# A change to a kernel

A Trainium2 kernel in raw Bass. Each change is traced through the code before it is run; then its result is given, and at the end why.

## The inputs

The reference program's inputs, by name, type and shape:

~~~text
x: float32 [32, 128, 128]
ctx_1024: float32 [32, 128, 128]
mask_BxS2_bf1: bool [32, 128]
mask_BxS_ik0: int32 [32, 128]
L0_xattn_Wq: float32 [128, 128]
L0_xattn_bq: float32 [128]
L0_xattn_Wk: float32 [128, 128]
L0_xattn_bk: float32 [128]
L0_xattn_Wv: float32 [128, 128]
L0_xattn_bv: float32 [128]
L0_xattn_Wo: float32 [128, 128]
L0_xattn_bo: float32 [128]
L0_ffn_w_gate: float32 [128, 8]
L0_ffn_w1: float32 [8, 128, 512]
L0_ffn_w2: float32 [8, 512, 128]
L1_xattn_Wq: float32 [128, 1024]
L1_xattn_Wkv: float32 [128, 2048]
L1_xattn_Wout: float32 [1024, 128]
L1_xattn_bout: float32 [128]
L1_ffn_w1: float32 [128, 512]
L1_ffn_b1: float32 [512]
L1_ffn_w2: float32 [512, 128]
L1_ffn_b2: float32 [128]
~~~

## The kernel

This version passes the check below. Parts that the changes do not touch are left out, as marked.

~~~python
import concourse.bass as bass
from concourse import mybir
from contextlib import ExitStack
FP32 = mybir.dt.float32
FP32R = mybir.dt.float32r
BF16 = mybir.dt.bfloat16
U8 = mybir.dt.uint8
U32 = mybir.dt.uint32
I32 = mybir.dt.int32
ALU = mybir.AluOpType
ACT = mybir.ActivationFunctionType
AXX = mybir.AxisListType.X
NB = 32
P = 128
NH = 16
G = 4
NU = NH // G
DH0 = P // NH
DH1 = 64
INNER = NH * DH1
PAIRS = INNER // P
NE = 8
HC = 4
REPS = 4
TILE = 2 * P
REGION = NB * P + TILE
MAX_TILES = 2 * NB * P // TILE + NE
EPS = 1e-5
KEYS_A = 5
KEYS_AHEAD = 12
FILL0 = 1e8
FILL1 = 1e6
def bf16_parts(value):
    import numpy as np
    parts, rest = [], np.float32(value)
    for _ in range(3):
        bits = np.array([rest], np.float32).view(np.uint32)
        part = ((bits + 0x7FFF + ((bits >> 16) & 1)) & 0xFFFF0000).astype(np.uint32).view(np.float32)[0]
        parts.append(float(part))
        rest = np.float32(rest - part)
    return parts
def over_steps(engine, step, first, last, ahead, behind=2, between=None, every=3):
    loop_start = (behind + 1) // 2
    loop_end = (NB - 1 - ahead) // 2
    for n in range(first, 2 * loop_start):
        step(n, n % 2)
    cuts = list(range(loop_start, loop_end, every)) + [loop_end] if between else [loop_start, loop_end]
    for k, (low, high) in enumerate(zip(cuts, cuts[1:])):
        if between:
            between(k)
        with engine.Fori(low, high) as i:
            step(i * 2, 0)
            step(i * 2 + 1, 1)
    if between:
        between(len(cuts) - 1)
    for n in range(2 * loop_end, last + 1):
        step(n, n % 2)
def exists(m):
    return not isinstance(m, int) or 0 <= m < NB
def loads(m, p):
    return 8 * (m - p) + 16
def is_sequence(k, m):
    return isinstance(m, int) and m == k
def upto(m, each=1, item=0):
    count = each * m + item + 1
    return min(count, each * NB) if isinstance(m, int) else count
def is_first(n):
    return isinstance(n, int) and n == -1
def wait(engine, semaphore, value):
    if isinstance(value, int) and value <= 0:
        return
    engine.wait_ge(semaphore, value)
def build(nc, x, ctx_in, mask_keys, mask_queries, wq0, bq0, wk0, bk0, wv0, bv0, wo0, bo0,
          gate_w, moe_w1, moe_w2, wq1, wkv1, wout1, bout1, ffn_w1, ffn_b1, ffn_w2, ffn_b2, out, c_dram, xs, ys):
    ctx = ExitStack()
    with ctx:
        def sb(name, shape, dt=FP32):
            return ctx.enter_context(nc.sbuf_tensor(name, shape, dt))
        def sem(name):
            return ctx.enter_context(nc.semaphore(name))
        v_dram = nc.dram_tensor("second_layer_values", (NB, P, INNER), FP32, kind="Internal").ap()
        ctx.enter_context(nc.allow_non_contiguous_dma(reason="small bias and weight layouts"))
        bank = [ctx.enter_context(nc.psum_tensor(f"bank{i}", [P, 512], FP32)) for i in range(8)]
        S_BANK, T_BANK = bank[0:2], bank[2:4]
        Y_BANK = (bank[4], bank[5], bank[6], bank[4])
        M_BANK, M2_BANK = bank[7], bank[5]
        O_BANK = bank[4][:, 3 * P:4 * P]
        FILL_BANK = bank[6]
        ident = sb("ident", [P, P])
        ones3 = sb("ones3", [P, P], BF16)
        one1 = sb("one1", [1, 1])
        expo = sb("expo", [P, 1])
        iota_e = sb("iota_e", [P, NE])
        iota_t = sb("iota_t", [P, NB - 1])
        region = sb("region", [P, NE])
        upper = sb("upper", [P, P], BF16)
        onesb = sb("onesb", [P, P], BF16)
        zero = sb("zero", [P, P])
        X = sb("X", [P, NB, P])
        nat0 = sb("nat0", [P, 4, P])
        wqkT = sb("wqkT", [P, 2, P])
        wv0T = sb("wv0T", [P, P])
        wo0T = sb("wo0T", [P, P])
# ... lines 104 to 108 left out
        brow = sb("brow", [P, 2, P], BF16)
# ... lines 110 to 116 left out
        YT = sb("YT", [P, 2, NH, P])
        VZ = YT[:, :, 0:PAIRS, :].rearrange("p a k (m w) -> p a (k m) w", w=DH1)
# ... lines 119 to 132 left out
        XN = sb("XN", [P, 2, P])
        CX = sb("CX", [P, 2, P])
        XCT = sb("XCT", [P, 2, 2, P])
        QF = sb("QF", [P, 2, NU, P])
        HF = sb("HF", [P, 2, NU, P])
        QC, KC, PARTS = QF[:, 0, 0, :], QF[:, 1, 0, :], HF[:, 0, :, :]
        wide = sb("wide", [P, 2 * 2 * PAIRS, P])
        XK = wide[:, 0:2, :]
        V_OUT = wide[:, PAIRS:2 * PAIRS, :].rearrange("p k s -> p (k s)")
        V1 = wide[:, 0:2 * PAIRS, :].rearrange("p (a k) s -> p a (k s)", a=2).rearrange("p a (h d) -> p a h d", h=NH)
        OT = wide[:, 2 * PAIRS:, :].rearrange("p (a k) s -> p a k s", a=2)
        OT0 = sb("OT0", [P, 2, P])
        RTS = sb("RTS", [P, P])
        RB = sb("RB", [P, P])
# ... lines 147 to 149 left out
        PR = sb("PR", [P, NU, G * P])
        PTC = w1[:, 0:NU, :]
        PT0 = [YT[:, g // 2, PAIRS + 4 * (g % 2):PAIRS + 4 * (g % 2) + 4, :].rearrange("p j s -> p (j s)") for g in range(NU)]
        XND = sb("XND", [P, P])
        XDT = sb("XDT", [P, P])
        H = sb("H", [P, 2, HC, P])
# ... lines 156 to 177 left out
        XL, XT, YB = (PR[:, k, 0:TILE].rearrange("p (h s) -> p h s", h=2) for k in range(3))
        gidx = sb("gidx", [P, 2, 2], U32)
        with ExitStack() as first_layer:
            KBD = first_layer.enter_context(nc.sbuf_tensor("KBD", [P, 2, NU, G, P], FP32R))
            QS = first_layer.enter_context(nc.sbuf_tensor("QS", [P, 2, NU, P], FP32R))
        KEYS = sb("KEYS", [P, KEYS_A, PAIRS, P])
        GY = QF[:, 0, :, :].rearrange("p (a i) s -> p a i s", a=2)
        acc = QF[:, 1, 0:2, :]
        ld_bias, ld_mask, ld_w0, ld_w1, ld_ffn = (sem(s) for s in ("ld_bias", "ld_mask", "ld_w0", "ld_w1", "ld_ffn"))
        ld_bqk, ld_gate, ld_x0, ld_x1, ld_x2, ld_x3, ld_mk, ld_w2 = (
            sem(s) for s in ("ld_bqk", "ld_gate", "ld_x0", "ld_x1", "ld_x2", "ld_x3", "ld_mk", "ld_w2"))
        const_ready, pool_self, dve_self = (sem(s) for s in ("const_ready", "pool_self", "dve_self"))
        set_pe, set_copy, rows_moved, bd_zeroed = (sem(s) for s in ("set_pe", "set_copy", "rows_moved", "bd_zeroed"))
        rows_zeroed = sem("rows_zeroed")
        c_ready = sem("c_ready")
        wq_scaled, ld_kv = sem("wq_scaled"), sem("ld_kv")
        wo_strips, ld_zero = sem("wo_strips"), ld_bqk
        parts_ready, out_stored = sem("parts_ready"), [sem("out_stored0"), sem("out_stored1")]
        def wait_apart(engine, *counts):
            counts = [(s, v if isinstance(v, int) else engine.to_reg(v)) for s, v in counts]
            engine.wait_ge(const_ready, 1)
            for s, v in counts:
                wait(engine, s, v)
        def names(prefix, words):
            return {w: sem(f"{prefix}_{w}") for w in words.split()}
        common = "stat var veps rstd xn ctx0 ctx1 tr xct "
        a = names("a", common + "kq v0 qc qh ql kc kh kl kw qw vc qs bd s mx e rd rb t pt0 pt1 pv rt rts oN o x pj pjv vst")
        c = names("c", common + "bias sh v0 v1 y yc s mx e rd nm t pt0 pt1 pv oT o x")
        rt = names("rt", "stat var veps rstd xn kept tr xct lg lgc top8 topi tope hot chosen cnt place next picked slots "
                         "placed sc0 sc1 padded zeroed counts tiles final egap")
        b = names("b", "xl tr xt h0 h1 hr0 hr1 y0 y1 yc0 yc1 st")
        mix = names("mix", "idx g0 g1 first done")
        kg = names("kg", "k kc")
# ... lines 211 to 214 left out
        def norm_dve_stats(dve, s, prev_x, m, p):
            if prev_x is not None:
                wait(dve, prev_x, m + 1)
            nc.vector.bn_stats(stats[:, p, :], X[:, m, :]).then_inc(s["stat"], 1)
            wait_apart(dve, (s["stat"], m + 1), (s["rstd"], m - 1))
            nc.vector.bn_aggr(mv[:, p, :], stats[:, p, :]).then_inc(s["var"], 1)
        def norm_pool(pool, s, m, p):
            p = 2 if s is d or s is rt else p
            wait_apart(pool, (s["var"], m + 1))
            nc.gpsimd.tensor_scalar(veps[:, p, :], mv[:, p, 1:2], EPS, None, ALU.add).then_inc(s["veps"], 1)
            wait(pool, s["veps"], m + 1)
            wait(pool, s["xn"], m if s is d or s is rt else m - 1)
            nc.gpsimd.tensor_tensor(rstd[:, p, :], veps[:, p, :], expo[:], ALU.pow).then_inc(s["rstd"], 1)
        def norm_dve_apply(dve, s, m, p):
            wait(dve, s["rstd"], m + 1)
            wait(dve, s["tr"], m - 1)
            nc.vector.tensor_scalar(XN[:, p, :], X[:, m, :], mv[:, p, 0:1], rstd[:, p, :],
                                    ALU.subtract, ALU.mult).then_inc(s["xn"], 1)
        def norm_alone_stats(dve, s, prev, m):
            wait_apart(dve, (prev, m + 1))
            nc.vector.bn_stats(stats[:, 2, :], X[:, bass.ds(m, 1), :].rearrange("p o d -> p (o d)")).then_inc(s["stat"], 1)
            wait_apart(dve, (s["stat"], m + 1), (s["rstd"], m))
            nc.vector.bn_aggr(mv[:, 2, :], stats[:, 2, :]).then_inc(s["var"], 1)
        def norm_alone_apply(dve, s, m):
            wait(dve, s["rstd"], m + 1)
            wait(dve, s["tr"], m)
            if s is rt:
                wait(dve, s["kept"], m)
            nc.vector.tensor_scalar(XND[:], X[:, bass.ds(m, 1), :].rearrange("p o d -> p (o d)"), mv[:, 2, 0:1],
                                    rstd[:, 2, :], ALU.subtract, ALU.mult).then_inc(s["xn"], 1)
        def load_ctx(sp, s, m, p):
            wait(sp, s["tr"], m - 1)
            sp.dma_start(CX[:, p, :], ctx_in[m]).then_inc(s[f"ctx{p}"], 16)
        def zero_last_tile(engine, e):
            fill = engine.value_load(fill_row[0:1, e:e + 1], min_val=e * REGION, max_val=e * REGION + NB * P)
            engine.dma_start(xs[bass.ds(fill, TILE), :].rearrange("(k p) d -> p k d", p=P),
                             zero[:].unsqueeze(1).broadcast_to([P, 2, P])).then_inc(ld_zero if e == 0 else rt["zeroed"], 16)
        def scale_pool(pool, s, m, p, g):
            wait(pool, s["rd"], NU * m + g + 1)
            unit = PR[:, g, :].rearrange("p (j k) -> p j k", j=G)
            nc.gpsimd.tensor_tensor(unit, unit, rden[:, p, G * g:G * g + G].unsqueeze(2).broadcast_to([P, G, P]),
                                    ALU.mult).then_inc(s["nm"], 1)
        def diagonal(p):
            first = VZ[:, p, 0:1, 0:DH0]
            return bass.AP(first.tensor, first.offset, [first.ap[0], [2 * DH1 + DH0, PAIRS], [DH1, 2], [1, DH0]])
        CTX_A, CTX_B = (t[:].bitcast(FP32).rearrange("p (k d) -> p k d", d=P) for t in (mk3, mk_bc))
        CT = H[:].rearrange("p a c s -> p (a c) s")
        def early(m):
            return isinstance(m, int) and m < KEYS_AHEAD
        def key_slot(m):
            if m < KEYS_A:
                return KEYS[:, m, :, :]
            if m < 9:
                return w2[:, 2 * (m - 5):2 * (m - 5) + 2, :, :].rearrange("p e c d -> p (e c) d")
            if m < 11:
                return w1[:, 2 * (m - 7):2 * (m - 7) + 2, :].rearrange("p e (c d) -> p (e c) d", d=P)
            return mk_rows[:].bitcast(FP32)[:, 0:INNER].rearrange("p (c d) -> p c d", d=P)
        def spread(m_parity, operand):
            base = 2 * 4 * P * m_parity + 4 * P * operand
            return ys[base:base + 4 * P, :]
# ... lines 275 to 301 left out
            def late_loads(k):
                piece[0] = k
                if k == 0:
                    sp.dma_start(X[:, 26:, :], x_v[:, 26:, :]).then_inc(ld_x3, 16)
                if k == 2:
                    for i, src in enumerate((bout1, ffn_b2)):
                        sp.dma_start(out_bias[:, i, :], src.partition_broadcast(P)).then_inc(ld_ffn, 16)
                    sp.wait_ge(set_copy, 3)
                    sp.dma_start(CTX_A[:, 0:KEYS_A, :], ctx_in[0:KEYS_A].rearrange("b s d -> s b d")).then_inc(ld_kv, 16)
                    sp.dma_start(fb1[:], ffn_b1.rearrange("(c p) -> p c", p=P)).then_inc(ld_ffn, 16)
# ... lines 312 to 334 left out
            def move_bias_rows():
                sp.wait_ge(rows_zeroed, 1)
                sp.wait_ge(parts_ready, 1)
                for r in range(3):
                    sp.dma_start(brow[r:r + 1, :, :], brow_b[0:1, :, r, :]).then_inc(rows_moved, 16)
# ... lines 340 to 403 left out
            def step1(n, p):
                q = 1 - p
                if exists(n + 2) and not early(n + 2):
                    load_ctx(sp, c, n + 2, p)
                if exists(n):
                    wait(sp, c["pv"], NU * (n - 1))
                    sp.dma_start(V1[:, p, :, :].rearrange("p h d -> p (h d)"), v_dram[n]).then_inc(c[f"v{p}"], 16)
                if exists(n - 3):
                    wait(sp, d["x"], n - 2)
                    sp.dma_start(out[n - 3], acc[:, q, :]).then_inc(out_stored[q], 16)
# ... lines 414 to 417 left out
        def _(pool):
# ... lines 419 to 425 left out
            nc.gpsimd.affine_select(out=ident[:], in_=ident[:], compare_op=ALU.not_equal, fill=1.0, base=0,
                                    pattern=[[-1, P]], channel_multiplier=1).then_inc(const_ready, 1)
            nc.gpsimd.memset(ones3[:], 1.0)
            nc.gpsimd.memset(brow[:], 0.0).then_inc(rows_zeroed, 1)
            flat_kbd = KBD[:].rearrange("p a g j s -> p a (g j s)").bitcast(FP32)
            nc.gpsimd.memset(flat_kbd[:, 0, :], 0.0).then_inc(bd_zeroed, 1)
# ... lines 432 to 447 left out
            def keep_rows(m, p):
                if exists(m):
                    wait_apart(pool, (rt["xn"], m + 1), *([(rt[f"sc{p}"], 2 * loads(m - 2, p))] if exists(m - 2) else []))
                    nc.gpsimd.tensor_copy(XK[:, p, :], XND[:]).then_inc(rt["kept"], 1)
            def scatter_rows(m, p):
                if exists(m):
                    for k in range(2):
                        wait_apart(pool, (rt["placed"], m + 1), (rt["kept"], m + 1))
                        nc.gpsimd.indirect_dma_start(xs, bass.IndirectOffsetOnAxis(scat_idx[:, p, k:k + 1], 0), XK[:, p, :],
                                                     None).then_inc(rt[f"sc{p}"], 16)
            def step0(n, p):
                q = 1 - p
                if exists(n + 1):
# ... lines 461 to 470 left out
                    norm_pool(pool, a, n + 3, q)
                if exists(n + 2):
                    wait_apart(pool, (a["kh"], n + 3), (a["kw"], 16 * (n + 2)))
                    nc.gpsimd.tensor_tensor(PARTS[:, 1, :].bitcast(FP32R), KC, PARTS[:, 0, :], ALU.subtract).then_inc(a["kl"], 1)
                if isinstance(n, int):
                    late_constants(n)
                if not is_sequence(NB + 2, n):
                    keep_rows(n - 3, q)
                    scatter_rows(n - 4, p)
                else:
                    scatter_rows(n - 4, p)
                    keep_rows(n - 3, q)
            over_steps(pool, step0, -3, NB + 3, 3, 4)
            pool.wait_ge(rows_zeroed, 3)
            pool.wait_ge(rt["counts"], 1)
            for e in range(1, NE):
                zero_last_tile(pool, e)
            pool.wait_ge(rt["tiles"], 1)
            total = pool.value_load(tile_start[0:1, NE:NE + 1], min_val=NE, max_val=MAX_TILES)
            pool.wait_ge(rt["padded"], 8 * 16)
            with pool.Fori(0, total) as t:
                wait_apart(pool, (b["yc0"], t + 1), (b["yc1"], t + 1))
                pool.dma_start(ys[bass.ds(t * TILE, TILE), :].rearrange("(p h) d -> p h d", h=2), YB).then_inc(b["st"], 16)
            pool.wait_ge(rt["final"], 1)
            pool.wait_ge(ld_ffn, 27 * 16)
            wait_apart(pool, (b["st"], total * 16))
            def step1(n, p):
# ... lines 498 to 500 left out
                if exists(n - 3):
                    wait_apart(pool, (d["xn"], n - 2))
                    xrow = X[:, bass.ds(n - 3, 1), :].rearrange("p o d -> p (o d)")
                    nc.gpsimd.tensor_tensor(xrow, xrow, out_bias[:, 1, :], ALU.add).then_inc(d["bias"], 1)
                if exists(n + 3):
                    wait_apart(pool, (mix["done"], n + 2))
# ... lines 507 to 520 left out
                if exists(n + 1):
                    wait_apart(pool, (c["xn"], n + 2))
                    xrow = X[:, bass.ds(n + 1, 1), :].rearrange("p o d -> p (o d)")
                    nc.gpsimd.tensor_tensor(xrow, xrow, out_bias[:, 0, :], ALU.add).then_inc(c["bias"], 1)
            over_steps(pool, step1, -3, NB + 2, 3, KEYS_AHEAD)
        @block.scalar
        def _(act):
# ... lines 528 to 530 left out
            def read_xct(s, m, p, both, free_sem, free_count):
                M_BANK = M2_BANK if s is a else bank[7]
                act.wait_ge(s["tr"], m + 1)
                wait(act, free_sem, free_count)
                k = 2 if both else 1
                nc.scalar.activation(XCT[:, p, 0:k, :], M_BANK[:, 0:k * P].rearrange("p (k s) -> p k s", k=k),
                                     ACT.Copy).then_inc(s["xct"], 1)
            def exponentials(s, m, p, g):
                if s is a:
                    wait_apart(act, (s["mx"], NU * m + g + 1), (s["t"], NU * (m - 1) + g + 1))
                else:
                    act.wait_ge(s["mx"], NU * m + g + 1)
                for j in range(G):
                    h = G * g + j
                    scored = (S_BANK[g % 2] if s is a else PR[:, g, :])[:, j * P:(j + 1) * P]
                    last = nc.scalar.activation(PR[:, g, j * P:(j + 1) * P], scored, ACT.Exp,
                                                bias=nmx[:, p, h:h + 1], accum_out=den[:, p, h:h + 1])
                last.then_inc(s["e"], 1)
            def fill_rows(m, g):
                wait_apart(act, (c["s"], NU * m + g + 1), (c["t"], NU * (m - 1) + g + 1))
                nc.scalar.activation(PR[:, g, :], S_BANK[g % 2][:], ACT.Identity,
                                     bias=fill_q[:, bass.ds(m, 1)]).then_inc(c["sh"], 1)
            def read_PT(s, m, g):
                act.wait_ge(s["t"], NU * m + g + 1)
                wait(act, s["pv"], NU * (m - 1) + g + 1)
                nc.scalar.activation(PTC[:, g, :] if s is c else PT0[g], T_BANK[g % 2][:], ACT.Copy).then_inc(s["pt1"], 1)
            def read_v_half(m, half):
                act.wait_ge(a["pj"], 2 * m + half + 1)
                if half == 0:
                    wait_apart(act, (a["vst"], 16 * m))
                nc.scalar.activation(V_OUT[:, 512 * half:512 * half + 512], bank[6][:], ACT.Copy).then_inc(a["pjv"], 1)
            def step0(n, p):
                q = 1 - p
                if exists(n + 2):
# ... lines 565 to 575 left out
                if exists(n - 1):
                    act.wait_ge(a["rt"], n)
                    wait(act, a["oN"], n - 1)
                    nc.scalar.activation(RTS[:], M2_BANK[:, 2 * P:3 * P], ACT.Copy).then_inc(a["rts"], 1)
                if exists(n):
                    exponentials(a, n, p, 2)
                if exists(n + 2):
                    act.wait_ge(a["qc"], n + 3)
                    wait(act, a["qw"], 32 * (n + 2))
                    nc.scalar.activation(PARTS[:, 2, :].bitcast(FP32R), QC, ACT.Copy).then_inc(a["qh"], 1)
                if exists(n):
                    exponentials(a, n, p, 3)
                    read_PT(a, n, 1)
                if exists(n + 1):
                    act.wait_ge(a["v0"], n + 2)
                    wait(act, a["pv"], NU * (n))
                    nc.scalar.activation(diagonal(q), bank[4][:, 2 * P:3 * P].rearrange("p (k t d) -> p k t d", k=PAIRS, t=2),
                                         ACT.Copy).then_inc(a["vc"], 1)
            over_steps(act, step0, -3, NB + 3, 3, 4)
            def read_keys(m, half):
                act.wait_ge(kg["k"], 2 * m + half + 1)
                out = (bank[6], bank[1])[half] if m < KEYS_A else bank[half]
                nc.scalar.activation(key_slot(m)[:, 4 * half:4 * half + 4, :].rearrange("p c s -> p (c s)"), out[:],
                                     ACT.Copy).then_inc(kg["kc"], 1)
            def read_contexts(group, others, first_bank, fifth):
                act.wait_ge(set_pe, group + 3)
                nc.scalar.activation(CT[:, 0:4, :].rearrange("p c s -> p (c s)"), first_bank[:], ACT.Copy)
                nc.scalar.activation(CT[:, 4:4 + others, :].rearrange("p c s -> p (c s)"), fifth[:, 0:others * P],
                                     ACT.Copy).then_inc(set_copy, 1)
            read_contexts(0, KEYS_A - 4, bank[0], bank[6])
            for m in range(3):
# ... lines 607 to 613 left out
            read_keys(3, 1)
            act.wait_ge(rt["counts"], 2)
            nc.scalar.activation(egap[:], gap[:], ACT.Exp).then_inc(rt["egap"], 1)
            read_keys(4, 0)
# ... lines 618 to 631 left out
                def read_heads(m, p, half):
                    act.wait_ge(c["pv"], NU * m + 2 * half + 2)
                    wait(act, c["o"], m - 1)
                    nc.scalar.activation(OT[:, p, 4 * half:4 * half + 4, :].rearrange("p c s -> p (c s)"), bank[5 + half][:],
                                         ACT.Copy).then_inc(c["oT"], 1)
# ... lines 637 to 661 left out
        def _(dve):
            chain = [0]
            def link(ins):
                chain[0] += 1
                ins.then_inc(dve_self, 1)
                dve.wait_ge(dve_self, chain[0])
            nc.vector.memset(VZ[:, 0], 0.0)
            def bias_rows():
                dve.wait_ge(ld_w2, 32)
                nc.vector.tensor_copy(XND[:].rearrange("p (t k d) -> p t k d", t=2, k=PAIRS),
                                      nat0[:, 3, :].rearrange("p (k t d) -> p t k d", k=PAIRS, t=2)).then_inc(wo_strips, 1)
                dve.wait_ge(ld_bias, 32)
                link(nc.vector.tensor_copy(brow_b[:, :, 0, :], brow_f[:, 0:2, 0, :]))
                link(nc.vector.tensor_tensor(brow_f[:, 0:2, 1, :], brow_f[:, 0:2, 0, :], brow_b[:, :, 0, :], ALU.subtract))
                link(nc.vector.tensor_copy(brow_b[:, :, 1, :], brow_f[:, 0:2, 1, :]))
                nc.vector.tensor_tensor(brow_b[:, :, 2, :], brow_f[:, 0:2, 1, :], brow_b[:, :, 1, :],
                                        ALU.subtract).then_inc(parts_ready, 1)
            def late_inputs(k):
                if k == 1:
                    dve.wait_ge(ld_x3, 48)
            def weights_and_masks(n):
# ... lines 683 to 692 left out
                if n == 0:
# ... lines 694 to 698 left out
                    nc.vector.tensor_scalar(mk_rows[0:3, 0:4 * P], mk3[0:3, 0:4 * P], -1.0, pcol[0:3, 0:1],
                                            ALU.add, ALU.mult).then_inc(set_copy, 1)
                    link(nc.vector.memset(VZ[:, 1], 0.0))
                if n == 1:
                    nc.vector.tensor_scalar(mk_rows[0:3, 4 * P:16 * P], mk3[0:3, 4 * P:16 * P], -1.0, pcol[0:3, 0:1],
                                            ALU.add, ALU.mult)
                if n == 2:
                    nc.vector.tensor_scalar(mk_rows[0:3, 16 * P:], mk3[0:3, 16 * P:], -1.0, pcol[0:3, 0:1],
                                            ALU.add, ALU.mult).then_inc(set_copy, 1)
                    dve.wait_ge(ld_mk, 32)
                    dve.wait_ge(rows_zeroed, 4)
                if n == 3:
                    dve.wait_ge(ld_x2, 32)
                    link(nc.vector.tensor_scalar(mq_f[:, 0, :], mq_i[:], -1.0, 1.0, ALU.mult, ALU.add))
                    nc.vector.tensor_scalar(mq_f[:, 1, :], mq_f[:, 0, :], -FILL1, None, ALU.mult).then_inc(c_ready, 1)
            def row_max(s, m, p, g):
                dve.wait_ge(s["s"] if s is a else s["sh"], NU * m + g + 1)
                scored = S_BANK[g % 2][:] if s is a else PR[:, g, :]
                nc.vector.tensor_reduce(nmx[:, p, G * g:G * g + G], scored.rearrange("p (j k) -> p j k", j=G),
                                        AXX, ALU.max, negate=True).then_inc(s["mx"], 1)
            def sums_reciprocal(s, m, p, g):
                dve.wait_ge(s["e"], NU * m + g + 1)
                nc.vector.reciprocal(rden[:, p, G * g:G * g + G], den[:, p, G * g:G * g + G]).then_inc(s["rd"], 1)
            def read_PT(s, m, g):
                dve.wait_ge(s["t"], NU * m + g + 1)
                wait(dve, s["pv"], NU * (m - 1) + g + 1)
                nc.vector.tensor_copy(PTC[:, g, :] if s is c else PT0[g], T_BANK[g % 2][:]).then_inc(s["pt0"], 1)
            def step0(n, p):
# ... lines 727 to 729 left out
                if exists(n - 4):
                    wait(dve, rt["hot"], n - 3)
                    nc.vector.tensor_tensor(chosen[:], hot1[:, 0, :], hot1[:, 1, :], ALU.add).then_inc(rt["chosen"], 1)
                if isinstance(n, int) and n == -1:
                    bias_rows()
                if isinstance(n, int) and n in (0, 1, 2):
                    weights_and_masks(n)
                if exists(n - 3):
                    dve.wait_ge(rt["tr"], n - 2)
                    wait(dve, rt["lg"], n - 3)
                    nc.vector.tensor_copy(XDT[:], M_BANK[:, 0:P]).then_inc(rt["xct"], 1)
                if exists(n + 3):
                    norm_dve_stats(dve, a, None, n + 3, q)
                if exists(n - 2):
                    dve.wait_ge(a["o"], n - 1)
                    xrow = X[:, bass.ds(n - 2, 1), :].rearrange("p o d -> p (o d)")
                    nc.vector.tensor_tensor(xrow, M2_BANK[:, 0:P], xrow, ALU.add).then_inc(a["x"], 1)
                if exists(n - 1):
                    dve.wait_ge(a["e"], NU * (n))
                    nc.vector.reciprocal(rden[:, q, :], den[:, q, :]).then_inc(a["rd"], 1)
                if exists(n):
                    row_max(a, n, p, 0)
                if exists(n - 4):
                    dve.wait_ge(rt["cnt"], n - 3)
                    nc.vector.tensor_tensor(place[:], M_BANK[:, 0:NE], next_row[:], ALU.add).then_inc(rt["place"], 1)
                    wait(dve, rt["place"], n - 3)
                    nc.vector.tensor_tensor(next_row[:], M_BANK[:, NE:2 * NE], next_row[:], ALU.add).then_inc(rt["next"], 1)
                if exists(n):
                    row_max(a, n, p, 1)
# ... lines 759 to 762 left out
                if exists(n - 4):
# ... lines 764 to 766 left out
                    nc.vector.tensor_reduce(slot_f[:, :, bass.ds(n - 4, 1)].rearrange("p k o -> p (k o)"), picked[:], AXX,
                                            ALU.add).then_inc(rt["slots"], 1)
                if exists(n - 3):
                    dve.wait_ge(rt["lg"], n - 2)
# ... lines 771 to 776 left out
                if exists(n + 2):
                    dve.wait_ge(a["kq"], n + 3)
                    wait(dve, a["kl"], n + 2)
                    nc.vector.scalar_tensor_tensor(KC, bank[4][:, 0:P], bqk[:, 1:2], mk_bc[:, bass.ds((n + 2) * P, P)],
                                                   ALU.add, ALU.mult).then_inc(a["kc"], 1)
                    dve.wait_ge(a["kc"], n + 3)
                    wait(dve, a["kw"], 16 * (n + 2))
# ... lines 784 to 786 left out
                    nc.vector.tensor_scalar(QC, bank[4][:, P:2 * P], float(DH0) ** -0.5, bqk[:, 0:1],
                                            ALU.mult, ALU.add).then_inc(a["qc"], 1)
                if exists(n):
                    row_max(a, n, p, 2)
# ... lines 791 to 800 left out
                    nc.vector.tensor_tensor(hot1[:], iota_e[:].unsqueeze(1).broadcast_to([P, 2, NE]),
                                            tope[:, :, bass.ds(n - 3, 1)].broadcast_to([P, 2, NE]), ALU.is_equal).then_inc(rt["hot"], 1)
                if exists(n):
                    row_max(a, n, p, 3)
                    read_PT(a, n, 0)
                if exists(n + 3):
                    norm_dve_apply(dve, a, n + 3, q)
                if exists(n - 1):
                    dve.wait_ge(a["pv"], NU * (n))
                    dve.wait_ge(a["rts"], n)
                    wait(dve, a["o"], n - 2)
                    nc.vector.tensor_tensor(OT0[:, q, :], O_BANK, RTS[:], ALU.mult).then_inc(a["oN"], 1)
            over_steps(dve, step0, -3, NB + 3, 3, 4, late_inputs)
            dve.wait_ge(rt["slots"], NB)
            dve.wait_ge(rt["next"], NB)
            dve.wait_ge(a["x"], NB)
            e_axis = iota_e[:].unsqueeze(1).broadcast_to([P, NB, NE])
            nc.vector.tensor_copy(fill_row[:], next_row[:]).then_inc(rt["counts"], 1)
            nc.vector.tensor_tensor(gap[:], topv[:, 1, :], topv[:, 0, :], ALU.subtract).then_inc(rt["counts"], 1)
            link(nc.vector.tensor_tensor(place[:], next_row[:], region[:], ALU.subtract))
            span = route[3].rearrange("p n e -> p e n")[:, :, 0:NB - 1]
            link(nc.vector.tensor_tensor(span, place[:].unsqueeze(2).broadcast_to([P, NE, NB - 1]),
                                         iota_t[:].unsqueeze(1).broadcast_to([P, NE, NB - 1]), ALU.is_gt))
            link(nc.vector.tensor_reduce(tiles[:, 0, 0:NE], span, AXX, ALU.add))
            link(nc.vector.memset(tiles[:, 1:3, :], 0.0))
# ... lines 826 to 857 left out
            def step1(n, p):
                q = 1 - p
                def read_y(m, p, g):
                    dve.wait_ge(c["y"], NU * m + g + 1)
                    wait(dve, c["s"], NU * (m - 1))
                    nc.vector.tensor_copy(YT[:, p, G * g:G * g + G, :].rearrange("p h s -> p (h s)"),
                                          Y_BANK[g][:]).then_inc(c["yc"], 3 if g == 2 and early(m) else 1)
                def add_experts(m, p, i, done):
                    xrow = X[:, bass.ds(m, 1), :].rearrange("p o d -> p (o d)")
                    nc.vector.scalar_tensor_tensor(xrow, GY[:, p, i, :], gate[:, i, bass.ds(m, 1)], xrow,
                                                   ALU.mult, ALU.add).then_inc(mix[done], 1)
                if exists(n):
                    read_y(n, p, 3)
# ... lines 871 to 873 left out
                if exists(n + 2):
                    dve.wait_ge(mix[f"g{p}"], 2 * loads(n + 2, p))
                    add_experts(n + 2, p, 0, "first")
                    wait_apart(dve, (mix["first"], n + 3))
                    add_experts(n + 2, p, 1, "done")
                if exists(n - 1):
# ... lines 880 to 893 left out
                if exists(n - 2):
                    dve.wait_ge(c["o"], n - 1)
                    dve.wait_ge(c["bias"], n - 1)
                    xrow = X[:, bass.ds(n - 2, 1), :].rearrange("p o d -> p (o d)")
                    nc.vector.tensor_tensor(xrow, bank[7][:, 0:P], xrow, ALU.add).then_inc(c["x"], 1)
                    norm_alone_stats(dve, d, c["x"], n - 2)
                if exists(n - 3):
# ... lines 901 to 925 left out
                    nc.vector.tensor_copy(XDT[:], bank[7][:, 0:P]).then_inc(d["xct"], 1)
# ... lines 927 to 932 left out
        def _(pe):
# ... lines 934 to 939 left out
            def late_weights(n):
                if n == -2:
                    pe.wait_ge(set_copy, 1)
                if n == 0:
# ... lines 944 to 946 left out
                    nc.tensor.transpose(bank[2][:, P:2 * P], XND[:], ident[:])
                    mm(bank[2][:, 2 * P:2 * P + 1], patt[:], one1[:], start=True, stop=True).then_inc(set_pe, 1)
                    pe.wait_ge(set_copy, 2)
                if n == 3:
# ... lines 951 to 953 left out
            def transpose_in(s, m, p, both, m_free=None, m_count=0):
                M_BANK = M2_BANK if s is a else bank[7]
                pe.wait_ge(s["xn"], m + 1)
                if both:
                    pe.wait_ge(s[f"ctx{p}"], loads(m, p) - (8 * KEYS_AHEAD if s is c else 0))
                if m_free is not None:
                    wait(pe, m_free, m_count)
                last = nc.tensor.transpose(M_BANK[:, 0:P], XN[:, p, :], ident[:])
                if both:
                    last = nc.tensor.transpose(M_BANK[:, P:2 * P], CX[:, p, :], ident[:])
                last.then_inc(s["tr"], 1)
            def transpose_unit(s, m, g):
                wait(pe, s["e"] if s is a else s["nm"], NU * m + g + 1)
                wait(pe, s[f"pt{g % 2}"], 2 * m + g // 2)
                for j in range(G):
                    last = nc.tensor.transpose(T_BANK[g % 2][:, j * P:(j + 1) * P], PR[:, g, j * P:(j + 1) * P], ident[:])
                last.then_inc(s["t"], 1)
            def turn_contexts(group, contexts, first_bank, other_bank):
                pe.wait_ge(ld_kv if group == 0 else ld_gate, 32)
                count = KEYS_A if group == 0 else KEYS_AHEAD - KEYS_A
                for i in range(count):
                    turned = nc.tensor.transpose((first_bank[:, i * P:(i + 1) * P] if i < 4 else other_bank[:, (i - 4) * P:(i - 3) * P]),
                                                 contexts[:, i, :], ident[:])
                turned.then_inc(set_pe, 1)
            def project_keys(m, half):
                first, out = (0, (bank[6], bank[1])) if m < KEYS_A else (KEYS_A, (bank[0], bank[1]))
                if m == first:
                    pe.wait_ge(set_copy, 4 if m < KEYS_A else 5)
                else:
                    pe.wait_ge(kg["kc"], 2 * m + half - 1)
                for j in range(G):
                    chunk = G * half + j
                    projected = mm(out[half][:, j * P:(j + 1) * P], wqk1[:, 1, chunk * P:(chunk + 1) * P],
                                   CT[:, m - first, :], start=True, stop=True)
                projected.then_inc(kg["k"], 1)
            def step0(n, p):
# ... lines 990 to 992 left out
                def scores(m, p, g):
                    waits = [(a["e"], NU * m + g - 1)]
                    if g == 0:
                        waits += [(a["qs"], 16 * (m + 1)), (a["bd"], 16 * G * (m + 1))]
                    wait_apart(pe, *waits)
                    mm(S_BANK[g % 2][:].rearrange("p (j k) -> p j k", j=G), ones3[:],
                       mk_rows[:, bass.ds(m * P, P)].unsqueeze(1).broadcast_to([P, G, P]), start=True, stop=False,
                       skip_group_check=True)
                    mm(S_BANK[g % 2][:], QS[:, p, g, :], KBD[:, p, g, :, :].rearrange("p j s -> p (j s)"),
                       start=False, stop=True, skip_group_check=True).then_inc(a["s"], 1)
                def values(m, p):
                    for h in range(NH):
                        g, j = h // G, h % G
                        last = mm(O_BANK[DH1 * (j % 2):DH1 * (j % 2) + DH1, :], VZ[:, p, h, :], PT0[g][:, j * P:(j + 1) * P],
                                  start=(h < 2), stop=(h >= NH - 2))
                        if j == G - 1:
                            last.then_inc(a["pv"], 1)
# ... lines 1010 to 1019 left out
                    transpose_unit(a, n - 1, 1)
                if exists(n - 3):
                    pe.wait_ge(rt["xn"], n - 2)
                    wait(pe, rt["lgc"], upto(n - 4))
                    if isinstance(n, int):
                        wait(pe, rt["next"], upto(n - 5))
                        wait(pe, rt["xct"], upto(n - 4))
                    nc.tensor.transpose(M_BANK[:, 0:P], XND[:], ident[:]).then_inc(rt["tr"], 1)
                if exists(n - 1):
                    transpose_unit(a, n - 1, 2)
                if exists(n - 2):
                    pe.wait_ge(a["oN"], n - 1)
                    wait(pe, a["rts"], upto(n - 2))
                    if isinstance(n, int):
                        wait(pe, a["xct"], upto(n + 1))
                        wait(pe, a["x"], upto(n - 3))
                    mm(M2_BANK[:, 0:P], OT0[:, p, :], wo0T[:], start=True, stop=False)
                    mm(M2_BANK[:, 0:P], ones3[:], brow[:, 1, :], start=False, stop=True).then_inc(a["o"], 1)
                if exists(n):
                    scores(n, p, 0)
                    if is_sequence(0, n):
                        pe.wait_ge(set_copy, 2)
                        pe.wait_ge(rows_moved, 48)
                    pe.wait_ge(a["xct"], n + 1)
                    wait(pe, a["oN"], upto(n - 2))
                    if isinstance(n, int):
                        wait(pe, a["qc"], upto(n + 1))
                        wait(pe, a["vc"], upto(n - 1))
                    mm(bank[4][:, 2 * P:3 * P], XCT[:, p, 1, :], wv0T[:], start=True, stop=False)
                    mm(bank[4][:, 2 * P:3 * P], ones3[:], brow[:, 0, :], start=False, stop=True).then_inc(a["v0"], 1)
                if exists(n - 4):
                    pe.wait_ge(rt["chosen"], n - 3)
                    wait(pe, rt["xct"], upto(n - 3))
                    if isinstance(n, int):
                        wait(pe, rt["lgc"], upto(n - 4))
                        wait(pe, rt["next"], upto(n - 5))
                    mm(M_BANK[:, 0:NE], upper[:], chosen[:], start=True, stop=True)
                    mm(M_BANK[:, NE:2 * NE], onesb[:], chosen[:], start=True, stop=True).then_inc(rt["cnt"], 1)
                if is_sequence(NB + 1, n):
                    project_keys(0, 0)
                    project_keys(0, 1)
                if exists(n + 2):
                    wait(pe, a["x"], upto(n - 2))
                    if isinstance(n, int):
                        wait(pe, a["rts"], upto(n - 2))
                        wait(pe, a["xct"], upto(n + 1))
                    transpose_in(a, n + 2, p, True)
                if exists(n):
                    scores(n, p, 1)
                if exists(n + 1):
                    if is_sequence(0, n + 1):
                        pe.wait_ge(ld_kv, 16)
                    pe.wait_ge(a["xct"], n + 2)
                    wait(pe, a["pjv"], upto(n, 2, 1))
                    if isinstance(n, int):
                        wait(pe, a["pjv"], upto(n, 2, 0))
                    mm(FILL_BANK[:], XCT[:, q, 1, :], wv1[:, 0:512], start=True, stop=True).then_inc(a["pj"], 1)
                if exists(n - 1):
                    transpose_unit(a, n - 1, 3)
                if exists(n + 2):
                    pe.wait_ge(a["xct"], n + 3)
                    wait(pe, a["vc"], upto(n))
                    if isinstance(n, int):
                        wait(pe, a["oN"], upto(n - 2))
                        wait(pe, a["qc"], upto(n + 1))
                    mm(bank[4][:, 0:P], wqkT[:, 1, :], XCT[:, p, 1, :], start=True, stop=True)
                    mm(bank[4][:, P:2 * P], wqkT[:, 0, :], XCT[:, p, 0, :], start=True, stop=True).then_inc(a["kq"], 1)
                if exists(n - 1):
                    pe.wait_ge(a["rb"], n)
                    wait(pe, a["xct"], upto(n + 2))
                    if isinstance(n, int):
                        wait(pe, a["x"], upto(n - 2))
                        wait(pe, a["rts"], upto(n - 2))
                    nc.tensor.transpose(M2_BANK[:, 2 * P:3 * P], RB[:], ident[:]).then_inc(a["rt"], 1)
                if exists(n - 3):
                    pe.wait_ge(rt["xct"], n - 2)
                    wait(pe, rt["next"], upto(n - 4))
                    if isinstance(n, int):
                        wait(pe, rt["xct"], upto(n - 3))
                        wait(pe, rt["lgc"], upto(n - 4))
                    mm(M_BANK[:, 0:NE], XDT[:], gw[:], start=True, stop=True).then_inc(rt["lg"], 1)
                if is_sequence(NB, n):
                    pe.wait_ge(a["e"], NU * NB)
# ... lines 1103 to 1110 left out
                if exists(n + 1):
                    pe.wait_ge(a["xct"], n + 2)
                    wait(pe, a["pjv"], upto(n + 1, 2, 0))
                    if isinstance(n, int):
                        wait(pe, a["pjv"], upto(n, 2, 1))
                    mm(FILL_BANK[:], XCT[:, q, 1, :], wv1[:, 512:1024], start=True, stop=True).then_inc(a["pj"], 1)
                if exists(n):
                    transpose_unit(a, n, 0)
# ... lines 1119 to 1124 left out
            def load_starts(k):
                if k == 0:
                    pe.wait_ge(rt["tiles"], 1)
                for e in range(k, k + 2 if k == NE - 1 else k + 1):
                    starts.append(pe.value_load(tile_start[0:1, e:e + 1], min_val=0, max_val=MAX_TILES))
# ... lines 1130 to 1141 left out
            def transpose_tile(t):
                pe.wait_ge(b["xl"], t * 16 + 16)
                for k in range(2):
                    last = nc.tensor.transpose(bank[2][:, k * P:(k + 1) * P], XL[:, k, :], ident[:])
                last.then_inc(b["tr"], 1)
# ... lines 1147 to 1173 left out
                def project_y(m, p, g):
                    for j in range(G):
                        chunk = G * (g % 2) + j
                        last = mm(Y_BANK[g][:, j * P:(j + 1) * P], wqk1[:, 1 - g // 2, chunk * P:(chunk + 1) * P],
                                  XCT[:, p, 1 - g // 2, :], start=True, stop=True)
                    last.then_inc(c["y"], 3 if g == 2 and early(m) else 1)
                def scores(m, p, pair):
                    keys = key_slot(m) if early(m) else KT1[:, p, :, :]
                    if isinstance(m, int) and m == 0:
                        pe.wait_ge(kg["kc"], 2 * KEYS_AHEAD)
                    wait(pe, c["yc"], NU * m + NU)
                    wait(pe, c["sh"], NU * m + 2 * pair)
                    for j in range(G):
                        chunk = G * pair + j
                        for r in range(2):
                            half = slice(DH1 * r, DH1 * r + DH1)
                            last = mm(S_BANK[r][:, j * P:(j + 1) * P], QT1[half, p, chunk, :], keys[half, chunk, :],
                                      start=True, stop=True)
                            if j == G - 1:
                                last.then_inc(c["s"], 1)
                def values(p, pair):
                    for j in range(G):
                        for r in range(2):
                            half = slice(DH1 * r, DH1 * r + DH1)
                            last = mm(bank[5 + pair][half, j * P:(j + 1) * P], V1[:, p, 2 * (G * pair + j) + r, :],
                                      PTC[:, 2 * pair + r, j * P:(j + 1) * P], start=True, stop=True)
                            if j == G - 1:
                                last.then_inc(c["pv"], 1)
# ... lines 1202 to 1305 left out
_INS = ["x", "ctx_1024", "mask_BxS2_bf1", "mask_BxS_ik0", "L0_xattn_Wq", "L0_xattn_bq", "L0_xattn_Wk", "L0_xattn_bk",
        "L0_xattn_Wv", "L0_xattn_bv", "L0_xattn_Wo", "L0_xattn_bo", "L0_ffn_w_gate", "L0_ffn_w1", "L0_ffn_w2",
        "L1_xattn_Wq", "L1_xattn_Wkv", "L1_xattn_Wout", "L1_xattn_bout", "L1_ffn_w1", "L1_ffn_b1", "L1_ffn_w2", "L1_ffn_b2"]
def kernel(**inputs):
# ... lines 1310 to 1314 left out
    for name in _INS:
        a = _np.ascontiguousarray(inputs[name])
        arrays[f"in_{name}_dram"] = a
        args.append(nc.dram_tensor(f"in_{name}_dram", a.shape, mybir.dt.from_np(a.dtype), kind="ExternalInput").ap())
    args.append(nc.dram_tensor("out_0_dram", (NB, P, P), FP32, kind="ExternalOutput").ap())
    args.append(nc.dram_tensor("query_mask_parts", (NB, 3, P), BF16, kind="Internal").ap())
    for name, rows in (("expert_inputs", NE * REGION), ("expert_outputs", MAX_TILES * TILE)):
        args.append(nc.dram_tensor(name, (rows, P), FP32, kind="Internal").ap())
# ... lines 1323 to 1326 left out
~~~

## The check

Each version is built for the chip and then run in the instruction-level simulator with its race detector on. The run must end, and the outputs must be finite and agree with the reference within bounds. A version can fail by a data race, a semaphore race, a deadlock, NaN or inf, wrong values, a read of memory that it has not written, or a refusal by the build. The simulator fills memory that was never written with NaN and refuses most reads of bytes that still belong to an earlier tile.

## Change 1, to the kernel above

~~~diff
--- before.py
+++ after.py
@@ -55,6 +55,13 @@
         between(len(cuts) - 1)
     for n in range(2 * loop_end, last + 1):
         step(n, n % 2)
+def straight_steps(step, first, last, ahead, behind, between=None, every=3):
+    loop_start, loop_end = (behind + 1) // 2, (NB - 1 - ahead) // 2
+    cuts = {2 * c: k for k, c in enumerate(list(range(loop_start, loop_end, every)) + [loop_end])}
+    for n in range(first, last + 1):
+        if between and n in cuts:
+            between(cuts[n])
+        step(n, n % 2)
 def exists(m):
     return not isinstance(m, int) or 0 <= m < NB
 def loads(m, p):
@@ -86,6 +93,7 @@
         M_BANK, M2_BANK = bank[7], bank[5]
         O_BANK = bank[4][:, 3 * P:4 * P]
         FILL_BANK = bank[6]
+        R_BANK = bank[5][:, 3 * P:4 * P]
         ident = sb("ident", [P, P])
         ones3 = sb("ones3", [P, P], BF16)
         one1 = sb("one1", [1, 1])
@@ -195,7 +203,8 @@
         parts_ready, out_stored = sem("parts_ready"), [sem("out_stored0"), sem("out_stored1")]
         def wait_apart(engine, *counts):
             counts = [(s, v if isinstance(v, int) else engine.to_reg(v)) for s, v in counts]
-            engine.wait_ge(const_ready, 1)
+            if not all(isinstance(v, int) for _, v in counts):
+                engine.wait_ge(const_ready, 1)
             for s, v in counts:
                 wait(engine, s, v)
         def names(prefix, words):
@@ -480,7 +489,7 @@
                 else:
                     scatter_rows(n - 4, p)
                     keep_rows(n - 3, q)
-            over_steps(pool, step0, -3, NB + 3, 3, 4)
+            straight_steps(step0, -3, NB + 3, 3, 4)
             pool.wait_ge(rows_zeroed, 3)
             pool.wait_ge(rt["counts"], 1)
             for e in range(1, NE):
@@ -591,7 +600,7 @@
                     wait(act, a["pv"], NU * (n))
                     nc.scalar.activation(diagonal(q), bank[4][:, 2 * P:3 * P].rearrange("p (k t d) -> p k t d", k=PAIRS, t=2),
                                          ACT.Copy).then_inc(a["vc"], 1)
-            over_steps(act, step0, -3, NB + 3, 3, 4)
+            straight_steps(step0, -3, NB + 3, 3, 4)
             def read_keys(m, half):
                 act.wait_ge(kg["k"], 2 * m + half + 1)
                 out = (bank[6], bank[1])[half] if m < KEYS_A else bank[half]
@@ -743,7 +752,7 @@
                 if exists(n - 2):
                     dve.wait_ge(a["o"], n - 1)
                     xrow = X[:, bass.ds(n - 2, 1), :].rearrange("p o d -> p (o d)")
-                    nc.vector.tensor_tensor(xrow, M2_BANK[:, 0:P], xrow, ALU.add).then_inc(a["x"], 1)
+                    nc.vector.tensor_tensor(xrow, R_BANK, xrow, ALU.add).then_inc(a["x"], 1)
                 if exists(n - 1):
                     dve.wait_ge(a["e"], NU * (n))
                     nc.vector.reciprocal(rden[:, q, :], den[:, q, :]).then_inc(a["rd"], 1)
@@ -810,7 +819,7 @@
                     dve.wait_ge(a["rts"], n)
                     wait(dve, a["o"], n - 2)
                     nc.vector.tensor_tensor(OT0[:, q, :], O_BANK, RTS[:], ALU.mult).then_inc(a["oN"], 1)
-            over_steps(dve, step0, -3, NB + 3, 3, 4, late_inputs)
+            straight_steps(step0, -3, NB + 3, 3, 4, late_inputs)
             dve.wait_ge(rt["slots"], NB)
             dve.wait_ge(rt["next"], NB)
             dve.wait_ge(a["x"], NB)
@@ -1029,12 +1038,12 @@
                     transpose_unit(a, n - 1, 2)
                 if exists(n - 2):
                     pe.wait_ge(a["oN"], n - 1)
-                    wait(pe, a["rts"], upto(n - 2))
-                    if isinstance(n, int):
+                    wait(pe, a["x"], upto(n - 3))
+                    if isinstance(n, int):
+                        wait(pe, a["rts"], upto(n - 2))
                         wait(pe, a["xct"], upto(n + 1))
-                        wait(pe, a["x"], upto(n - 3))
-                    mm(M2_BANK[:, 0:P], OT0[:, p, :], wo0T[:], start=True, stop=False)
-                    mm(M2_BANK[:, 0:P], ones3[:], brow[:, 1, :], start=False, stop=True).then_inc(a["o"], 1)
+                    mm(R_BANK, OT0[:, p, :], wo0T[:], start=True, stop=False)
+                    mm(R_BANK, ones3[:], brow[:, 1, :], start=False, stop=True).then_inc(a["o"], 1)
                 if exists(n):
                     scores(n, p, 0)
                     if is_sequence(0, n):
@@ -1059,10 +1068,10 @@
                     project_keys(0, 0)
                     project_keys(0, 1)
                 if exists(n + 2):
-                    wait(pe, a["x"], upto(n - 2))
-                    if isinstance(n, int):
+                    wait(pe, a["xct"], upto(n + 1))
+                    if isinstance(n, int):
+                        wait(pe, a["x"], upto(n - 2))
                         wait(pe, a["rts"], upto(n - 2))
-                        wait(pe, a["xct"], upto(n + 1))
                     transpose_in(a, n + 2, p, True)
                 if exists(n):
                     scores(n, p, 1)
~~~

### Trace

**Step 1. The diff by hunk.**
- `straight_steps` is new: a fully unrolled driver for `step`, with the same `between` cuts.
- `R_BANK = bank[5][:, 3 * P:4 * P]` is new: fp32 columns 384 to 511 of the bank that is also `M2_BANK`.
- `wait_apart` waits on `const_ready` only when some count is a register value.
- Pool, ACT and DVE run `step0` through `straight_steps`.
- The DVE residual add, which raises `a["x"]`, reads `R_BANK` instead of `M2_BANK[:, 0:P]`.
- The PE output projection, which raises `a["o"]`, writes `R_BANK`. Its unconditional wait becomes `a["x"]`; `a["rts"]` moves under `isinstance(n, int)`.
- PE `transpose_in(a, n + 2, ...)` has unconditional `a["xct"]`; `a["x"]` moves under `isinstance(n, int)`.

**Step 2. Does `straight_steps` visit the same steps and cuts?** With ahead=3 and behind=4, `loop_start` = 5//2 = 2 and `loop_end` = 28//2 = 14. The old form ran n = -3..3 as integers, 4..27 in loops and 28..35 as integers. Its cuts [2, 5, 8, 11, 14] called `between(0..4)` before n = 4, 10, 16, 22 and 28. The new dictionary is {4:0, 10:1, 16:2, 22:3, 28:4}, called before the same steps. `late_inputs(1)` therefore still waits before n = 10. Parity is `n % 2`, as before. The sequences agree.

**Step 3. What newly happens because n is an integer in steps 4..27?** On DVE, `n in (0, 1, 2)` and `n == -1` are unaffected. On Pool, `late_constants(n)` is now also called for 4..27; its body is left out, so nothing is concluded there. `bass.ds(n - 2, 1)` takes an integer already in the head steps. Counts such as `2 * loads(m - 2, p)` stay the same numbers.

**Step 4. Which reads relied on the dropped `const_ready` wait?** On Pool, `expo` is read by the `ALU.pow` instruction. The Trainium skill's GPSIMD page says consecutive Pool instructions are no barrier between Q7 cores. Before the pow stands `wait(pool, s["veps"], m + 1)`, raised by a later Pool instruction than the set-up. On PE, `ident` is first needed in `step0` behind `pe.wait_ge(s["xn"], m + 1)`. That comes from DVE after `rstd`, which comes from Pool after set-up. DVE's `iota_e` read follows many `rstd` waits. These are covered without `const_ready`.

**Step 5. Is `R_BANK` legal and written before its read?** It is 128 fp32 columns inside one 2 KiB bank, written by TensorE and read by DVE, with the SBUF row as the only other tensor input. The projection pair is `start=True` then `start=False`, adjacent on PE. The first clears all of bank 5's written bits, but transposes there accumulate nothing, so no partial sum is lost. `dve.wait_ge(a["o"], n - 1)` orders the read after the write.

**Step 6. Is the new projection write safe against every reader of bank 5?** Take n = 10, writing row 8. It waits `a["oN"]` >= 9 and `a["x"]` >= 8, so the add of row 7 has finished with `R_BANK`. For `rts` of row 8: DVE's `oN` of row 8 itself waited `dve.wait_ge(a["rts"], n)`, so that ACT read is done. For `xct` of row 11: the `kq` block of step 9 waited `a["xct"]` >= 12. This write is ordered against all three readers even without the integer-only waits.

**Step 7. Is `transpose_in` safe against the add?** At n = 10 it writes columns 0 to 255 of bank 5 for row 12. The add of row 8 reads columns 384 to 511 of that bank on DVE. The bytes differ, but the PSUM page of the Trainium skill says that TensorE writing and VectorE reading one bank and quadrant together collide, disjoint columns included. The accesses cover all 128 partitions, so quadrants do not separate them.

With integer n, the line `wait(pe, a["x"], upto(n - 2))` demands `a["x"]` >= 9, and the add is finished. With a loop register, only `wait(pe, a["xct"], upto(n + 1))` remains, and the previous step's `kq` already met it.

**Step 8. Does another PE wait cover row 8's add?** Between the projection and `transpose_in` stand:
- `scores(10, p, 0)`: waits on `e` of earlier units, `qs` and `bd`, none produced after this add.
- `v0`: waits `xct` >= 11 and `oN` >= 9; that `oN` precedes the projection.
- `cnt`: waits `rt["chosen"]` and `rt["xct"]`. On DVE both come earlier in step 10 than the add.
- `transpose_in`: waits `xn` >= 13, raised by DVE at the end of step 9, and its context load.

None follows the add. The later `rt` transpose is covered through `rb`, if that comes from `rd`, which DVE issues after the add. So a register n leaves `transpose_in` of row 12 unordered with the add of row 8. In the old code the unconditional `a["x"]` wait ordered them.

**Step 9. Does PE run `step0` with a register n?** The driver call lies in the left-out lines 1119 to 1124. The diff converts Pool, ACT and DVE but shows no PE driver hunk. The printed PE code has a register branch in `upto` and guards `isinstance(n, int)`. `late_weights` ends at n == 3, the last integer head step of `over_steps`. This points to a loop over n = 4..27 but does not prove it.

**Step 10. Do the printed lines treat banks as hazards elsewhere?** `kq` writes bank 4 columns 0 to 255 and waits unconditionally on `a["vc"]`, which marks a read of columns 256 to 383. The old bank 5 chain was projection after `rts`, transposes after `x`, `rt` after `xct`: each write waited for the latest reader. The new waits break one link of that chain.

**Step 11. Weighing.** The drivers, dropped `const_ready` waits, operand shapes and projection hold. The riskiest access is `transpose_in` into bank 5 beside DVE's read of `R_BANK`. If PE still loops, 24 middle steps have no order there, a bank conflict. If the hidden PE driver is unrolled, the integer-only `a["x"]` wait closes it. The evidence leans to a loop, so a PSUM bank race is forecast with moderate confidence.

Verdict before the run: it fails with a data race (chance of passing: 42 in 100).

### Result

The version failed with a data race.

~~~text
PsumBankConflict: PSUM bank conflict (core 0): PE WRITE(bank5) and the earlier DVE READ(bank5) both use PSUM bank 5, partitions 0-31, and nothing orders them: the earlier instruction is DVE instruction #105 and engine PE is only synchronized with DVE instructions through #102.
Prior Instruction I-6172 : DVE TensorTensor wait:S[a_o]>=3 out=[dt.float32@X_set+256:[[4096, 128], [1, 128]]] in=[dt.float32@bank5_set+384:[[512, 128], [1, 128]], dt.float32@X_set+256:[[4096, 128], [1, 128]]] op=AluOpType.add  update:S[a_x]++1
Current Instruction I-10139 :  PE Matmult wait:S[a_ctx0]>=R[PE_tmp_10136] out=[dt.float32@bank5_set:[[512, 128], [1, 128]]] in=[dt.float32@ident_set:[[128, 128], [1, 128]], dt.float32@XN_set:[[256, 128], [1, 128]]] start_tensor_calc=True stop_tensor_calc=True is_transpose=True tile_size=(128, 128) tile_position=(0, 0) 
~~~

## Trying a fix

Steps 7 and 8 found it. I-6172, DVE #105, adds row 2 from bank 5; I-10139 is the `XN` transpose at register n = 4, PE synchronized only through #102. The repair must supply `a["x"]` >= n - 1 before `transpose_in`; `kq` already covers the demoted `xct` wait.

~~~diff
--- before.py
+++ after.py
@@ -1069,7 +1069,7 @@
                     project_keys(0, 1)
                 if exists(n + 2):
-                    wait(pe, a["xct"], upto(n + 1))
-                    if isinstance(n, int):
-                        wait(pe, a["x"], upto(n - 2))
+                    wait(pe, a["x"], upto(n - 2))
+                    if isinstance(n, int):
+                        wait(pe, a["xct"], upto(n + 1))
                         wait(pe, a["rts"], upto(n - 2))
                     transpose_in(a, n + 2, p, True)
~~~

The unconditional `a["x"]` wait puts each add before the next bank 5 transpose, and through `tr` before the ACT read of that bank. The projection that feeds the add is issued earlier on PE, so no cycle of waits arises. Reads by `rts` stay ordered through `oN`. What remains is a fault hidden in the left-out lines: `late_constants` at steps 4 to 27, or a bank wait after the loops. That risk is moderate. Chance of passing: 86 in 100.

The patched version passed the check.

The run confirms that the `a["x"]` wait closes the conflict in the simulator; the patched version was not run on a chip. It cures the fault by order and adds none beyond what the shared bank needs. It puts the waits before `transpose_in` back as they were in the kernel above, so it gives up the overlap of these transposes with the residual add, and it keeps `R_BANK` and the unrolled drivers. The other demoted waits and the `const_ready` hunk were not tested alone.

## Why change 1 failed

The PSUM page of the Trainium skill decides the case: TensorE writing and VectorE reading one bank and quadrant at once collide, disjoint columns included. Before the change, the unconditional `wait(pe, a["x"], upto(n - 2))` kept the transposes behind the add. On a chip the pair does harm if the two overlap: the page reports `PSUM_COLLISION` and wrong data, though no run of this kernel shows it.

The trace in hindsight. The forecast was right. Steps 7 and 8 decided it: they found the exact pair, worked at n = 10 (`a["x"]` >= 9), where the run met it at n = 4 (`a["x"]` >= 3).

Step 9 rested on the left-out PE driver and leaned to a loop; the register in the message settles that, so the closing doubt about an unrolled driver falls away. Step 8's clearing of `qs` and `bd` rested on left-out producers, and the message confirms that nothing ordered the pair. Step 4's claim about the first use of `ident` on PE rested on left-out lines too. The dropped `const_ready` wait stays in the patched version, which settles it for the simulator only.

To carry over. When waits on a shared PSUM bank are swapped between an unconditional line and an `isinstance(n, int)` branch, evaluate the register case alone and check that each PE write still follows the latest reader of that bank in the same quadrants, whatever columns it reads.
